# A change to a kernel

A Trainium2 kernel in Tile for eight cores. Each change is traced through the code before it is run; then its result is given, and at the end why.

## The inputs

From the reference program:

~~~python
kernel_name = 'mk_macaron_d1_jaxref_r8_867f2d'
_drawn_inputs = setup_float32
def setup_float32(seed: int=0):
    np.random.seed(seed)
    _w = jnp.asarray
    def _L0_attn_setup():
        import jax, jax.numpy as jnp
        import numpy as np
        B, L, D = (2, 256, 128)
        H, HD = (16, 64)
        LD = 32
        key = jax.random.key(0)
        ks = jax.random.split(key, 6)
        s = lambda fan_in: 1.0 / np.sqrt(fan_in)
        x_bld = jax.random.normal(ks[0], (B, L, D), dtype=jnp.float32)
        Wq = jax.random.normal(ks[1], (D, H, HD), dtype=jnp.float32) * s(D)
        Wkv_down = jax.random.normal(ks[2], (D, LD), dtype=jnp.float32) * s(D)
        Wk_up = jax.random.normal(ks[3], (LD, H, HD), dtype=jnp.float32) * s(LD)
        Wv_up = jax.random.normal(ks[4], (LD, H, HD), dtype=jnp.float32) * s(LD)
        Wout = jax.random.normal(ks[5], (H, HD, D), dtype=jnp.float32) * s(H * HD)
        return {'x_bld': x_bld, 'Wq': Wq, 'Wkv_down': Wkv_down, 'Wk_up': Wk_up, 'Wv_up': Wv_up, 'Wout': Wout}
    _L0_attn_in = _L0_attn_setup()
    def _L0_ffn_setup():
        import jax, jax.numpy as jnp
        import numpy as np
        INT4_QMAX = 7.0
        def simulate_quantize_int4(w):
            scale = jnp.max(jnp.abs(w)) / INT4_QMAX
            q = jnp.clip(jnp.round(w / scale), -8.0, 7.0)
            return q * scale
        key = jax.random.key(0)
        k_x, k_w, k_bias, k_a, k_b = jax.random.split(key, 5)
        d_in, features, rank = (128, 128, 16)
        x = jax.random.normal(k_x, (4, 1024, d_in), dtype=jnp.float32)
        kernel = jax.random.normal(k_w, (d_in, features), dtype=jnp.float32)
        bias = jax.random.normal(k_bias, (features,), dtype=jnp.float32)
        a = jax.random.normal(k_a, (d_in, rank), dtype=jnp.float32) * (1.0 / np.sqrt(d_in))
        b = jax.random.normal(k_b, (rank, features), dtype=jnp.float32) * 0.01
        return {'x': x, 'kernel': kernel, 'bias': bias, 'a': a, 'b': b}
    _L0_ffn_in = _L0_ffn_setup()
    _d = {'L0_attn_x_bld': _L0_attn_in['x_bld'], 'L0_attn_Wq': _L0_attn_in['Wq'], 'L0_attn_Wkv_down': _L0_attn_in['Wkv_down'], 'L0_attn_Wk_up': _L0_attn_in['Wk_up'], 'L0_attn_Wv_up': _L0_attn_in['Wv_up'], 'L0_attn_Wout': _L0_attn_in['Wout'], 'L0_ffn_kernel': _L0_ffn_in['kernel'], 'L0_ffn_bias': _L0_ffn_in['bias'], 'L0_ffn_a': _L0_ffn_in['a'], 'L0_ffn_b': _L0_ffn_in['b']}
    _x0 = _d['L0_attn_x_bld']
    _d['L0_attn_x_bld'] = jax.random.normal(jax.random.fold_in(jax.random.key(0), 1), (16, 512, 128), dtype=_x0.dtype)
    del _x0
    return _d
def setup_float32(seed=0):
    import zlib
    import numpy as np
    out = dict(_drawn_inputs(seed))
    spreads = {}
    factors = {'L0_ffn_a': 8.0, 'L0_ffn_b': 8.0}
    for name, (base, spread) in spreads.items():
        noise = np.random.default_rng([zlib.crc32(name.encode()), seed]).standard_normal(out[name].shape)
        drawn = base * np.exp(spread * noise) if base else spread * noise
        out[name] = jnp.asarray(drawn.astype(out[name].dtype))
    for name, factor in factors.items():
        out[name] = (out[name] * factor).astype(out[name].dtype)
    return out
def setup_inputs():
    return {k: jnp.asarray(v).astype(jnp.bfloat16) for k, v in setup_float32(0).items()}
~~~

## The kernel

This version passes the check below.

~~~python
import concourse.bass as bass
from concourse import mybir
from concourse.libnrt import PhysicalAddress, get_dma_mask_from_physical, logical_to_physical_core_id
BF = mybir.dt.bfloat16
F32 = mybir.dt.float32
ALU = mybir.AluOpType
ACTF = mybir.ActivationFunctionType
AX = mybir.AxisListType
NT = 8
MAGIC = 12582912.0
R7 = 0.14285714924335479736328125
def input_shard_spec():
    return {"L0_attn_x_bld": (("core_a", "core_b", "hbm"), None, None)}
def kernel(tc, ins, outs):
    nc = tc.nc
    out = outs[0]
    x = ins["L0_attn_x_bld"]
    Wq, Wkv = ins["L0_attn_Wq"], ins["L0_attn_Wkv_down"]
    Wk, Wv, Wo = ins["L0_attn_Wk_up"], ins["L0_attn_Wv_up"], ins["L0_attn_Wout"]
    kern, bias, la, lb = ins["L0_ffn_kernel"], ins["L0_ffn_bias"], ins["L0_ffn_a"], ins["L0_ffn_b"]
    V, S, G, PE = nc.vector, nc.scalar, nc.gpsimd, nc.tensor
    with tc.sbuf_pool(name="cst", bufs=1) as cst, \
         tc.sbuf_pool(name="wk", bufs=2) as wk, \
         tc.sbuf_pool(name="pp", bufs=6) as pp, \
         tc.psum_pool(name="ps", bufs=2) as ps, \
         tc.psum_pool(name="py", bufs=2) as py, \
         tc.psum_pool(name="pm", bufs=2) as pm:
        def m_tile(shape, dt, name):
            return pm.tile(shape, dt, name=name, tag="m")
        x_sb = cst.tile([128, NT, 128], BF, name="x_sb")
        xv = x.rearrange("b (t p) d -> p (b t) d", p=128)
        kern_sb = cst.tile([128, 128], BF, name="kern_sb")
        wq_sb = cst.tile([128, 8, 128], BF, name="wq_sb")
        wk_sb = cst.tile([32, 8, 128], BF, name="wk_sb")
        a_sb = cst.tile([128, 16], BF, name="a_sb")
        b_sb = cst.tile([16, 128], BF, name="b_sb")
        wkv_sb = cst.tile([128, 32], BF, name="wkv_sb")
        bias_bc = cst.tile([128, 128], BF, name="bias_bc")
        wv_sb = cst.tile([32, 8, 128], BF, name="wv_sb")
        wo_sb = cst.tile([128, 8, 128], BF, name="wo_sb")
        nc.sync.dma_start(out=kern_sb[:], in_=kern[:, :])
        S.dma_start(out=x_sb[:, 0:4, :], in_=xv[:, 0:4, :])
        nc.sync.dma_start(out=a_sb[:], in_=la[:, :])
        S.dma_start(out=wk_sb[:], in_=Wk.rearrange("c (p two) k -> c p (two k)", two=2))
        S.preload_act_table_set("natural_log_exp_and_others")
        nc.sync.dma_start(out=b_sb[:], in_=lb[:, :])
        nc.sync.dma_start(out=wq_sb[:], in_=Wq.rearrange("d (p two) k -> d p (two k)", two=2))
        nc.sync.dma_start(out=wkv_sb[:], in_=Wkv[:, :])
        nc.sync.dma_start(out=bias_bc[:], in_=bias.rearrange("(o f) -> o f", o=1).to_broadcast((128, 128)))
        nc.sync.dma_start(out=x_sb[:, 4:8, :], in_=xv[:, 4:8, :])
        nc.sync.dma_start(out=wv_sb[:], in_=Wv.rearrange("c (p two) k -> c p (two k)", two=2))
        nc.sync.dma_start(out=wo_sb[:], in_=Wo.rearrange("(p two) k o -> (two k) p o", two=2))
        ones = cst.tile([128, 128], BF, name="ones")
        ident = cst.tile([128, 128], BF, name="ident")
        cen = cst.tile([128, 128], BF, name="cen")
        wkT = cst.tile([128, 8, 2, 32], BF, name="wkT")
        wkvZ = cst.tile([128, 640], BF, name="wkvZ")
        eps = cst.tile([128, 1], F32, name="eps")
        mhalf = cst.tile([128, 4], F32, name="mhalf")
        v1 = cst.tile([128, NT, 33], BF, name="v1")
        wvT = cst.tile([128, 8, 128], BF, name="wvT")
        recv = cst.tile([128, 8, NT, 128], BF, name="recv")
        V.memset(ones[:], 1.0)
        G.memset(cen[:], -1.0 / 128)
        G.affine_select(out=ident[:], in_=ones[:], pattern=[[-1, 128]], base=0, channel_multiplier=1,
                        compare_op=ALU.is_equal, fill=0.0)
        G.affine_select(out=cen[:], in_=cen[:], pattern=[[-1, 128]], base=0, channel_multiplier=1,
                        compare_op=ALU.not_equal, fill=127.0 / 128)
        V.memset(wkT[:], 0.0)
        V.memset(wkvZ[:], 0.0)
        V.memset(eps[:], 1e-5)
        V.memset(v1[:], 1.0)
        V.memset(mhalf[:], -0.5)
        V.memset(wvT[:], 0.0)
        G.memset(recv[:, :, 6:8, :], 0.0)
        x1 = cst.tile([128, NT, 128], BF, name="x1")
        xpb = cst.tile([128, NT, 128], F32, name="xpb")
        x1nT = cst.tile([128, NT, 128], BF, name="x1nT")
        xT = cst.tile([128, NT, 128], BF, name="xT")
        latZ = cst.tile([128, NT, 4, 128], BF, name="latZ")
        qT = cst.tile([128, 2, 4, 512], BF, name="qT")
        r_all = cst.tile([128, NT, 16], F32, name="r_all")
        weff = cst.tile([128, 128], BF, name="weff")
        wc = cst.tile([128, 128], BF, name="wc")
        hb = cst.tile([128, 128], BF, name="hb")
        wqk = cst.tile([128, 4, 128], BF, name="wqk")
        wvo = cst.tile([128, 4, 128], BF, name="wvo")
        osb = cst.tile([128, NT, 128], BF, name="osb")
        def weights_quant():
            small = lambda n: cst.tile([128, 1], F32, name=n)
            amax = cst.tile([128, 1], BF, name="amax")
            V.tensor_reduce(out=amax[:], in_=kern_sb[:], axis=AX.X, op=ALU.max, apply_absolute_value=True)
            pa = m_tile([1, 128], BF, "pa")
            PE.transpose(pa[:], amax[:], ident[:])
            gmax = cst.tile([1, 1], BF, name="gmax")
            V.tensor_reduce(out=gmax[:], in_=pa[:], axis=AX.X, op=ALU.max)
            pg = m_tile([128, 1], F32, "pg")
            PE.matmul(pg[:], ones[0:1, :], gmax[:], start=True, stop=True)
            yield
            rg, gm, s0, e0, e1, scale = small("rg"), small("gm"), small("s0"), small("e0"), small("e1"), small("scale")
            rinv, d0, d1, nd, hs = small("rinv"), small("d0"), small("d1"), small("nd"), small("hs")
            q0 = cst.tile([128, 128], F32, name="q0")
            q1 = cst.tile([128, 128], F32, name="q1")
            V.tensor_copy(gm[:], pg[:])
            V.reciprocal(rg[:], pg[:])
            V.tensor_scalar(out=s0[:], in0=gm[:], scalar1=R7, scalar2=None, op0=ALU.mult)
            V.tensor_scalar(out=rinv[:], in0=rg[:], scalar1=7.0, scalar2=None, op0=ALU.mult)
            V.scalar_tensor_tensor(out=e0[:], in0=s0[:], scalar=-8.0, in1=gm[:], op0=ALU.mult, op1=ALU.add)
            V.tensor_scalar(out=q0[:], in0=kern_sb[:], scalar1=rinv[:], scalar2=384.0, op0=ALU.mult, op1=ALU.add)
            V.tensor_tensor(out=e1[:], in0=e0[:], in1=s0[:], op=ALU.add)
            V.tensor_scalar(out=q0[:], in0=q0[:], scalar1=-384.0, scalar2=None, op0=ALU.add)
            V.scalar_tensor_tensor(out=scale[:], in0=e1[:], scalar=R7, in1=s0[:], op0=ALU.mult, op1=ALU.add)
            V.scalar_tensor_tensor(out=d0[:], in0=scale[:], scalar=-8.0, in1=gm[:], op0=ALU.mult, op1=ALU.add)
            V.tensor_scalar(out=hs[:], in0=scale[:], scalar1=0.5, scalar2=None, op0=ALU.mult)
            V.tensor_tensor(out=d1[:], in0=d0[:], in1=scale[:], op=ALU.add)
            V.tensor_tensor(out=nd[:], in0=d1[:], in1=rg[:], op=ALU.mult)
            V.scalar_tensor_tensor(out=q1[:], in0=q0[:], scalar=nd[:], in1=q0[:], op0=ALU.mult, op1=ALU.add)
            V.tensor_scalar(out=q1[:], in0=q1[:], scalar1=MAGIC, scalar2=-MAGIC, op0=ALU.add, op1=ALU.add)
            V.tensor_scalar(out=q1[:], in0=q1[:], scalar1=-8.0, scalar2=7.0, op0=ALU.max, op1=ALU.min)
            yield
            pat = m_tile([16, 128], BF, "pat")
            PE.transpose(pat[:], a_sb[:], ident[:])
            aT = cst.tile([16, 128], BF, name="aT")
            S.mul(aT[:], pat[:], 0.5)
            pab = m_tile([128, 128], F32, "pab")
            PE.matmul(pab[:], aT[:], b_sb[:], start=True, stop=True)
            V.scalar_tensor_tensor(out=weff[:], in0=q1[:], scalar=hs[:], in1=pab[:], op0=ALU.mult, op1=ALU.add)
            yield
            pc = m_tile([128, 128], F32, "pc")
            PE.matmul(pc[:], cen[:], weff[:], start=True, stop=True)
            S.copy(wc[:], pc[:])
            yield
        def weights_qk():
            wqT = cst.tile([128, 8, 128], BF, name="wqT")
            pk = m_tile([128, 8, 32], BF, "pk")
            for i in range(8):
                PE.transpose(pk[:, i, :], wk_sb[:, i, :], ident[0:32, 0:32])
            S.copy(wkT[0:64, :, 0, :], pk[0:64, :, :])
            S.copy(wkT[64:128, :, 1, :], pk[64:128, :, :])
            yield
            for half in range(2):
                pt = m_tile([128, 4, 128], BF, "pt")
                for i in range(4):
                    PE.transpose(pt[:, i, :], wq_sb[:, half * 4 + i, :], ident[:])
                S.copy(wqT[:, half * 4:half * 4 + 4, :], pt[:])
                yield
            pw = m_tile([128, 8, 64], F32, "pw")
            for i in range(8):
                PE.matmul(pw[:, i, :], wqT[:, i, :], wkT[:, i, :, :], start=(i == 0), stop=(i == 7), skip_group_check=True)
            S.copy(wqk[:], pw[:].rearrange("p (g i) c -> p g (i c)", g=4))
            V.tensor_copy(wkvZ[:].rearrange("p (r z) -> p r z", z=160)[:, :, 0:32],
                          wkv_sb[:].unsqueeze(1).to_broadcast((128, 4, 32)))
            yield
        def weights_vo():
            pv = m_tile([128, 8, 32], BF, "pv")
            for i in range(8):
                PE.transpose(pv[:, i, :], wv_sb[:, i, :], ident[0:32, 0:32])
            for par in range(2):
                for hh in range(2):
                    V.tensor_copy(
                        wvT[hh * 64:hh * 64 + 64, par::2, par * 64 + hh * 32:par * 64 + hh * 32 + 32],
                        pv[hh * 64:hh * 64 + 64, par::2, :])
            yield
            po = m_tile([128, 4, 128], F32, "po")
            for i in range(8):
                PE.matmul(po[:, i // 2, :], wvT[:, i, :], wo_sb[:, i, :], start=(i == 0), stop=(i == 7),
                          skip_group_check=True)
            V.tensor_copy(wvo[:], po[:])
            yield
        def stats(src, n, fast):
            st = wk.tile([128, 4, 6], F32, name="st")
            mv = wk.tile([128, 4, 2], F32, name="mv")
            rs = wk.tile([128, 4], F32, name="rs")
            for i in range(n):
                V.bn_stats(out=st[:, i, :], in_=src[:, i, :])
            for i in range(n):
                V.bn_aggr(out=mv[:, i, :], in_=st[:, i, :])
            ve = wk.tile([128, 4], F32, name="ve")
            if fast:
                S.activation(ve[:, 0:n], mv[:, 0:n, 1], ACTF.Ln, bias=eps[:])
                S.activation(rs[:, 0:n], ve[:, 0:n], ACTF.Exp, scale=-0.5)
            else:
                G.tensor_scalar(out=ve[:, 0:n], in0=mv[:, 0:n, 1], scalar1=1e-5, scalar2=None, op0=ALU.add)
                G.tensor_tensor(out=rs[:, 0:n], in0=ve[:, 0:n], in1=mhalf[:, 0:n], op=ALU.pow)
            return mv, rs
        def norm(src, mv, rs, i, dst):
            V.tensor_scalar(out=dst, in0=src, scalar1=mv[:, i, 0:1], scalar2=rs[:, i:i + 1],
                            op0=ALU.subtract, op1=ALU.mult)
        rs1 = {}
        def raw(t0, n, on_act):
            cp = S.copy if on_act else V.tensor_copy
            mv, rs = stats(x_sb[:, t0:t0 + n, :], n, on_act)
            for i in range(n):
                rs1[t0 + i] = rs[:, i:i + 1]
            pt = m_tile([128, n, 128], BF, "ptx")
            for i in range(n):
                PE.transpose(pt[:, i, :], x_sb[:, t0 + i, :], ident[:])
            cp(xT[:, t0:t0 + n, :], pt[:])
            yield
        def bias_add(t0, n):
            G.tensor_tensor(out=xpb[:, t0:t0 + n, :], in0=x_sb[:, t0:t0 + n, :],
                            in1=hb[:].unsqueeze(1).to_broadcast((128, n, 128)), op=ALU.add)
        def front(t, on_act, act_rs):
            b, c0 = t // 4, (t % 4) * 128
            cp = S.copy if on_act else V.tensor_copy
            pf = m_tile([128, 128], F32, "pf")
            PE.matmul(pf[:], xT[:, t, :], wc[:], start=True, stop=True)
            V.scalar_tensor_tensor(out=x1[:, t, :], in0=pf[:], scalar=rs1[t], in1=xpb[:, t, :], op0=ALU.mult, op1=ALU.add)
            xn2 = wk.tile([128, 128], BF, name="xn2")
            mv, rs = stats(x1[:, t:t + 1, :], 1, act_rs)
            norm(x1[:, t, :], mv, rs, 0, xn2[:])
            yield
            pt2 = m_tile([128, 128], BF, "pt2")
            PE.transpose(pt2[:], xn2[:], ident[:])
            cp(x1nT[:, t, :], pt2[:])
            yield
            pl = m_tile([128, 4, 128], F32, "pl")
            for j in range(4):
                PE.matmul(pl[:, j, :], wkvZ[:, j * 128:j * 128 + 128], x1nT[:, t, :], start=(j == 0), stop=(j == 3),
                          skip_group_check=True)
            cp(latZ[:, t, :, :], pl[:])
            pq = m_tile([128, 4, 128], F32, "pq")
            for g in range(4):
                PE.matmul(pq[:, g, :], wqk[:, g, :], x1nT[:, t, :], start=(g == 0), stop=(g == 3), skip_group_check=True)
            V.tensor_copy(qT[:, b, :, c0:c0 + 128], pq[:])
            yield
            pvv = m_tile([128, 32], F32, "pvv")
            PE.matmul(pvv[:], x1nT[:, t, :], wkv_sb[:], start=True, stop=True)
            V.tensor_copy(v1[:, t, 0:32], pvv[:])
            yield
        def tail(t, yn, last):
            pt = m_tile([128, 4, 128], BF, "pty")
            for g in range(4):
                PE.transpose(pt[:, g, :], yn[:, g, :, :].rearrange("p a c -> p (a c)"), ident[:])
            ynT = wk.tile([128, 4, 128], BF, name="ynT")
            V.tensor_copy(ynT[:], pt[:])
            yield
            po = m_tile([128, 128], F32, "pox")
            for g in range(4):
                PE.matmul(po[:], ynT[:, g, :], wvo[:, g, :], start=(g == 0), stop=(g == 3))
            x2 = wk.tile([128, 1, 128], BF, name="x2")
            V.tensor_tensor(out=x2[:, 0, :], in0=po[:], in1=x1[:, t, :], op=ALU.add)
            yield
            x2b = wk.tile([128, 128], F32, name="x2b")
            pt3 = m_tile([128, 128], BF, "pt3")
            PE.transpose(pt3[:], x2[:, 0, :], ident[:])
            xT3 = wk.tile([128, 128], BF, name="xT3")
            mv, rs = stats(x2, 1, last)
            (S.copy if last else V.tensor_copy)(xT3[:], pt3[:])
            (V if last else G).tensor_tensor(out=x2b[:], in0=x2[:, 0, :], in1=hb[:], op=ALU.add)
            yield
            pf = m_tile([128, 128], F32, "pf3")
            PE.matmul(pf[:], xT3[:], wc[:], start=True, stop=True)
            V.scalar_tensor_tensor(out=osb[:, t, :], in0=pf[:], scalar=rs[:, 0:1], in1=x2b[:], op0=ALU.mult, op1=ALU.add)
            yield
        chunks = []
        for t in range(NT):
            for jp in range(2):
                kbs = [t % 4] + list(range(t % 4))
                for i, kb in enumerate(kbs):
                    chunks.append((t // 4, t % 4, jp, kb, i == 0, i == len(kbs) - 1))
        state = {}
        def emit_S(c):
            b, qt, jp, kb, first, last = c
            s = ps.tile([128, 2, 4, 128], F32, name="s")
            for jj in range(2):
                PE.matmul(s[:, jj, :, :], latZ[:, b * 4 + kb, jp * 2 + jj, :],
                          qT[:, b, :, qt * 128:qt * 128 + 128], start=True, stop=True)
            p = pp.tile([128, 2, 4, 128], BF, name="p")
            S.activation(p[:], s[:], ACTF.Exp, scale=0.125)
            if kb == qt:
                G.affine_select(out=p[:], in_=p[:], pattern=[[0, 8], [1, 128]], base=0, channel_multiplier=-1,
                                compare_op=ALU.is_ge, fill=0.0)
            return p
        def emit_AV(c, p):
            b, qt, jp, kb, first, last = c
            t = b * 4 + qt
            if first:
                state["y", t, jp] = py.tile([128, 4, 2, 33], F32, name="y")
                if jp == 0:
                    state["yn", t] = wk.tile([128, 4, 4, 32], BF, name="yn")
            y, yn = state["y", t, jp], state["yn", t]
            for g in range(4):
                for jj in range(2):
                    PE.matmul(y[:, g, jj, :], p[:, jj, g, :], v1[:, b * 4 + kb, :],
                              start=first and g == 0 and jj == 0, stop=last and g == 3 and jj == 1,
                              skip_group_check=True)
            if last:
                rr = r_all[:, t, jp * 8:jp * 8 + 8].rearrange("p (g j) -> p g j", g=4)
                V.reciprocal(rr, y[:, :, :, 32])
                V.tensor_tensor(out=yn[:, :, jp * 2:jp * 2 + 2, :], in0=y[:, :, :, 0:32],
                                in1=rr.unsqueeze(3).to_broadcast((128, 4, 2, 32)), op=ALU.mult)
                if jp == 1:
                    tails.append((t, tail(t, yn, t == NT - 1)))
        fronts, tails = [], []
        def step(q):
            while q:
                if next(q[0][1], 0) == 0:
                    t = q.pop(0)[0]
                    if q is tails:
                        finished(t)
                    continue
                return True
            return False
        def need(t):
            while any(tt == t for tt, _ in fronts):
                step(fronts)
        ov = out.rearrange("(r b) (t p) d -> p r (b t) d", r=8, p=128)
        def broadcast(i, t0, n):
            inc = cc.remote_dma_broadcast_einops(recv[:, :, t0:t0 + n, :], osb[:, t0:t0 + n, :],
                                                 remote_sem=cc.sems[i], repeat="R p t c -> S p R t c")
            cc.wait_inc(cc.sems[i], inc, acquire=[recv[:, :, t0:t0 + n, :]])
            for r in range(8):
                nc.sync.dma_start(out=ov[:, r, t0:t0 + n, :], in_=recv[:, r, t0:t0 + n, :])
        def finished(t):
            if t == 3:
                broadcast(0, 0, 4)
            if t == 5:
                broadcast(1, 4, 2)
        with tc.collective(replica_groups=[list(range(8))], shared_outs=[recv[:]], sems=4) as cc:
            S.mul(hb[:], bias_bc[:], 0.5)
            bias_add(0, 1)
            bias_add(1, 3)
            wq_g, qk_g, f0 = weights_quant(), weights_qk(), front(0, True, True)
            next(wq_g)
            for _ in raw(0, 4, True):
                pass
            next(wq_g)
            next(qk_g)
            next(wq_g)
            next(qk_g), next(qk_g)
            next(wq_g)
            for _ in range(3):
                next(f0, 0), next(qk_g, 0)
            for _ in f0:
                pass
            f1 = front(1, True, True)
            for _ in f1:
                pass
            fronts.append((-1, weights_vo()))
            fronts.append((2, front(2, False, False)))
            fronts.append((3, front(3, False, False)))
            bias_add(4, 4)
            fronts.append((-1, raw(4, 4, False)))
            for t in range(4, NT):
                fronts.append((t, front(t, False, False)))
            pend = []
            LAG = 2
            for i, c in enumerate(chunks):
                need(c[0] * 4 + c[1])
                p = emit_S(c)
                pend.append((c, p))
                if len(pend) > LAG:
                    emit_AV(*pend.pop(0))
                step(tails)
                step(fronts)
            while pend:
                emit_AV(*pend.pop(0))
                step(tails)
            while tails:
                step(tails)
            for arm in tc.SwitchCoreId([mybir.EngineType.Pool], n=128):
                rank = arm.logical % 8
                root = logical_to_physical_core_id(arm.logical - rank, trn_type="TRN2")
                me = arm.pa.phys
                for i, t in enumerate((6, 7)):
                    if rank:
                        pa = PhysicalAddress.from_phys(root)
                        cc.remote_dma(recv[:, rank, t, :], osb[:, t, :], remote_sem=cc.sems[2 + i], pid=pa.pnc,
                                      routing_id=pa.rid, dma_engine_mask=get_dma_mask_from_physical(me, root))
                    else:
                        total = sum(bin(get_dma_mask_from_physical(
                            logical_to_physical_core_id(arm.logical + r, trn_type="TRN2"), me)).count("1")
                            for r in range(1, 8))
                        G.tensor_copy(recv[:, 0, t, :], osb[:, t, :])
                        cc.wait_inc(cc.sems[2 + i], total, acquire=[recv[:, :, t, :]])
            for t in (6, 7):
                for r in range(0, 8, 2):
                    (nc.sync if r % 4 else S).dma_start(out=ov[:, r:r + 2, t, :], in_=recv[:, r:r + 2, t, :])
~~~

## The check

Each version is built for the chip and then run in the instruction-level simulator with its race detector on. The run must end, and the outputs must be finite and agree with the reference within bounds. A version can fail by a data race, a semaphore race, a deadlock, NaN or inf, wrong values, a read of memory that it has not written, or a refusal by the build. The simulator fills memory that was never written with NaN and refuses most reads of bytes that still belong to an earlier tile. Tile gives a tile its slot at its first write; tiles of one tag take their slots in the order in which the code first writes them, while other ready work may be reordered; a deadlock over slots is found when the kernel is built.

## Change 1, to the kernel above

~~~diff
--- before.py
+++ after.py
@@ -73,11 +73,16 @@
         V.memset(mhalf[:], -0.5)
         V.memset(wvT[:], 0.0)
         G.memset(recv[:, :, 6:8, :], 0.0)
+        warm = cst.tile([128, 512], BF, name="warm")
+        V.memset(warm[:], 0.0)
         x1 = cst.tile([128, NT, 128], BF, name="x1")
         xpb = cst.tile([128, NT, 128], F32, name="xpb")
         x1nT = cst.tile([128, NT, 128], BF, name="x1nT")
         xT = cst.tile([128, NT, 128], BF, name="xT")
         latZ = cst.tile([128, NT, 4, 128], BF, name="latZ")
+        lat4 = cst.tile([128, 4, 128], BF, name="lat4")
+        wkv4 = cst.tile([128, 4, 32], BF, name="wkv4")
+        V.memset(latZ[:, 4:8, :, :], 0.0)
         qT = cst.tile([128, 2, 4, 512], BF, name="qT")
         r_all = cst.tile([128, NT, 16], F32, name="r_all")
         weff = cst.tile([128, 128], BF, name="weff")
@@ -86,71 +91,59 @@
         wqk = cst.tile([128, 4, 128], BF, name="wqk")
         wvo = cst.tile([128, 4, 128], BF, name="wvo")
         osb = cst.tile([128, NT, 128], BF, name="osb")
-        def weights_quant():
-            small = lambda n: cst.tile([128, 1], F32, name=n)
-            amax = cst.tile([128, 1], BF, name="amax")
-            V.tensor_reduce(out=amax[:], in_=kern_sb[:], axis=AX.X, op=ALU.max, apply_absolute_value=True)
-            pa = m_tile([1, 128], BF, "pa")
-            PE.transpose(pa[:], amax[:], ident[:])
-            gmax = cst.tile([1, 1], BF, name="gmax")
-            V.tensor_reduce(out=gmax[:], in_=pa[:], axis=AX.X, op=ALU.max)
-            pg = m_tile([128, 1], F32, "pg")
-            PE.matmul(pg[:], ones[0:1, :], gmax[:], start=True, stop=True)
-            yield
-            rg, gm, s0, e0, e1, scale = small("rg"), small("gm"), small("s0"), small("e0"), small("e1"), small("scale")
-            rinv, d0, d1, nd, hs = small("rinv"), small("d0"), small("d1"), small("nd"), small("hs")
-            q0 = cst.tile([128, 128], F32, name="q0")
-            q1 = cst.tile([128, 128], F32, name="q1")
-            V.tensor_copy(gm[:], pg[:])
-            V.reciprocal(rg[:], pg[:])
-            V.tensor_scalar(out=s0[:], in0=gm[:], scalar1=R7, scalar2=None, op0=ALU.mult)
-            V.tensor_scalar(out=rinv[:], in0=rg[:], scalar1=7.0, scalar2=None, op0=ALU.mult)
-            V.scalar_tensor_tensor(out=e0[:], in0=s0[:], scalar=-8.0, in1=gm[:], op0=ALU.mult, op1=ALU.add)
-            V.tensor_scalar(out=q0[:], in0=kern_sb[:], scalar1=rinv[:], scalar2=384.0, op0=ALU.mult, op1=ALU.add)
-            V.tensor_tensor(out=e1[:], in0=e0[:], in1=s0[:], op=ALU.add)
-            V.tensor_scalar(out=q0[:], in0=q0[:], scalar1=-384.0, scalar2=None, op0=ALU.add)
-            V.scalar_tensor_tensor(out=scale[:], in0=e1[:], scalar=R7, in1=s0[:], op0=ALU.mult, op1=ALU.add)
-            V.scalar_tensor_tensor(out=d0[:], in0=scale[:], scalar=-8.0, in1=gm[:], op0=ALU.mult, op1=ALU.add)
-            V.tensor_scalar(out=hs[:], in0=scale[:], scalar1=0.5, scalar2=None, op0=ALU.mult)
-            V.tensor_tensor(out=d1[:], in0=d0[:], in1=scale[:], op=ALU.add)
-            V.tensor_tensor(out=nd[:], in0=d1[:], in1=rg[:], op=ALU.mult)
-            V.scalar_tensor_tensor(out=q1[:], in0=q0[:], scalar=nd[:], in1=q0[:], op0=ALU.mult, op1=ALU.add)
-            V.tensor_scalar(out=q1[:], in0=q1[:], scalar1=MAGIC, scalar2=-MAGIC, op0=ALU.add, op1=ALU.add)
-            V.tensor_scalar(out=q1[:], in0=q1[:], scalar1=-8.0, scalar2=7.0, op0=ALU.max, op1=ALU.min)
-            yield
-            pat = m_tile([16, 128], BF, "pat")
-            PE.transpose(pat[:], a_sb[:], ident[:])
-            aT = cst.tile([16, 128], BF, name="aT")
-            S.mul(aT[:], pat[:], 0.5)
-            pab = m_tile([128, 128], F32, "pab")
-            PE.matmul(pab[:], aT[:], b_sb[:], start=True, stop=True)
-            V.scalar_tensor_tensor(out=weff[:], in0=q1[:], scalar=hs[:], in1=pab[:], op0=ALU.mult, op1=ALU.add)
-            yield
-            pc = m_tile([128, 128], F32, "pc")
-            PE.matmul(pc[:], cen[:], weff[:], start=True, stop=True)
-            S.copy(wc[:], pc[:])
-            yield
-        def weights_qk():
-            wqT = cst.tile([128, 8, 128], BF, name="wqT")
-            pk = m_tile([128, 8, 32], BF, "pk")
-            for i in range(8):
-                PE.transpose(pk[:, i, :], wk_sb[:, i, :], ident[0:32, 0:32])
-            S.copy(wkT[0:64, :, 0, :], pk[0:64, :, :])
-            S.copy(wkT[64:128, :, 1, :], pk[64:128, :, :])
-            yield
-            for half in range(2):
-                pt = m_tile([128, 4, 128], BF, "pt")
-                for i in range(4):
-                    PE.transpose(pt[:, i, :], wq_sb[:, half * 4 + i, :], ident[:])
-                S.copy(wqT[:, half * 4:half * 4 + 4, :], pt[:])
-                yield
-            pw = m_tile([128, 8, 64], F32, "pw")
-            for i in range(8):
-                PE.matmul(pw[:, i, :], wqT[:, i, :], wkT[:, i, :, :], start=(i == 0), stop=(i == 7), skip_group_check=True)
-            S.copy(wqk[:], pw[:].rearrange("p (g i) c -> p g (i c)", g=4))
-            V.tensor_copy(wkvZ[:].rearrange("p (r z) -> p r z", z=160)[:, :, 0:32],
-                          wkv_sb[:].unsqueeze(1).to_broadcast((128, 4, 32)))
-            yield
+        def small(n):
+            return cst.tile([128, 1], F32, name=n)
+        def warm_up(n):
+            for _ in range(n):
+                pz = ps.tile([128, 2, 4, 128], F32, name="s")
+                PE.matmul(pz[:, 0, :, :], ident[:], warm[:], start=True, stop=True)
+        def stats(src, n, mv):
+            st = wk.tile([128, 4, 6], F32, name="st")
+            for i in range(n):
+                V.bn_stats(out=st[:, i, :], in_=src[:, i, :])
+            for i in range(n):
+                V.bn_aggr(out=mv[:, i, :], in_=st[:, i, :])
+        def rstd(mv, n, on_act):
+            ve = wk.tile([128, 4], F32, name="ve")
+            rs = wk.tile([128, 4], F32, name="rs")
+            if on_act:
+                S.activation(ve[:, 0:n], mv[:, 0:n, 1], ACTF.Ln, bias=eps[:])
+                S.activation(rs[:, 0:n], ve[:, 0:n], ACTF.Exp, scale=-0.5)
+            else:
+                G.tensor_scalar(out=ve[:, 0:n], in0=mv[:, 0:n, 1], scalar1=1e-5, scalar2=None, op0=ALU.add)
+                G.tensor_tensor(out=rs[:, 0:n], in0=ve[:, 0:n], in1=mhalf[:, 0:n], op=ALU.pow)
+            return rs
+        def new_mv():
+            return wk.tile([128, 4, 2], F32, name="mv")
+        def norm(src, mv, rs, i, dst):
+            V.tensor_scalar(out=dst, in0=src, scalar1=mv[:, i, 0:1], scalar2=rs[:, i:i + 1],
+                            op0=ALU.subtract, op1=ALU.mult)
+        def ffn_psum(t, w, xt):
+            pf = m_tile([128, 128], F32, "pf")
+            PE.matmul(pf[:], xt, w[:], start=True, stop=True)
+            return pf
+        def put_x1(t, pf, rs):
+            V.scalar_tensor_tensor(out=x1[:, t, :], in0=pf[:], scalar=rs, in1=xpb[:, t, :], op0=ALU.mult, op1=ALU.add)
+        def q_psum(t):
+            pq = m_tile([128, 4, 128], F32, "pq")
+            for g in range(4):
+                PE.matmul(pq[:, g, :], wqk[:, g, :], x1nT[:, t, :], start=(g == 0), stop=(g == 3), skip_group_check=True)
+            return pq
+        def lat_psum(t):
+            pl = m_tile([128, 4, 128], F32, "pl")
+            for j in range(4):
+                PE.matmul(pl[:, j, :], wkvZ[:, j * 128:j * 128 + 128], x1nT[:, t, :], start=(j == 0), stop=(j == 3),
+                          skip_group_check=True)
+            return pl
+        def v_proj(t):
+            pvv = m_tile([128, 32], F32, "pvv")
+            PE.matmul(pvv[:], x1nT[:, t, :], wkv_sb[:], start=True, stop=True)
+            V.tensor_copy(v1[:, t, 0:32], pvv[:])
+        def q_cols(t):
+            return qT[:, t // 4, :, (t % 4) * 128:(t % 4) * 128 + 128]
+        def bias_add(t0, n):
+            G.tensor_tensor(out=xpb[:, t0:t0 + n, :], in0=x_sb[:, t0:t0 + n, :],
+                            in1=hb[:].unsqueeze(1).to_broadcast((128, n, 128)), op=ALU.add)
         def weights_vo():
             pv = m_tile([128, 8, 32], BF, "pv")
             for i in range(8):
@@ -167,66 +160,53 @@
                           skip_group_check=True)
             V.tensor_copy(wvo[:], po[:])
             yield
-        def stats(src, n, fast):
-            st = wk.tile([128, 4, 6], F32, name="st")
-            mv = wk.tile([128, 4, 2], F32, name="mv")
-            rs = wk.tile([128, 4], F32, name="rs")
-            for i in range(n):
-                V.bn_stats(out=st[:, i, :], in_=src[:, i, :])
-            for i in range(n):
-                V.bn_aggr(out=mv[:, i, :], in_=st[:, i, :])
-            ve = wk.tile([128, 4], F32, name="ve")
-            if fast:
-                S.activation(ve[:, 0:n], mv[:, 0:n, 1], ACTF.Ln, bias=eps[:])
-                S.activation(rs[:, 0:n], ve[:, 0:n], ACTF.Exp, scale=-0.5)
-            else:
-                G.tensor_scalar(out=ve[:, 0:n], in0=mv[:, 0:n, 1], scalar1=1e-5, scalar2=None, op0=ALU.add)
-                G.tensor_tensor(out=rs[:, 0:n], in0=ve[:, 0:n], in1=mhalf[:, 0:n], op=ALU.pow)
-            return mv, rs
-        def norm(src, mv, rs, i, dst):
-            V.tensor_scalar(out=dst, in0=src, scalar1=mv[:, i, 0:1], scalar2=rs[:, i:i + 1],
-                            op0=ALU.subtract, op1=ALU.mult)
-        rs1 = {}
-        def raw(t0, n, on_act):
-            cp = S.copy if on_act else V.tensor_copy
-            mv, rs = stats(x_sb[:, t0:t0 + n, :], n, on_act)
-            for i in range(n):
-                rs1[t0 + i] = rs[:, i:i + 1]
-            pt = m_tile([128, n, 128], BF, "ptx")
-            for i in range(n):
-                PE.transpose(pt[:, i, :], x_sb[:, t0 + i, :], ident[:])
-            cp(xT[:, t0:t0 + n, :], pt[:])
-            yield
-        def bias_add(t0, n):
-            G.tensor_tensor(out=xpb[:, t0:t0 + n, :], in0=x_sb[:, t0:t0 + n, :],
-                            in1=hb[:].unsqueeze(1).to_broadcast((128, n, 128)), op=ALU.add)
-        def front(t, on_act, act_rs):
-            b, c0 = t // 4, (t % 4) * 128
-            cp = S.copy if on_act else V.tensor_copy
-            pf = m_tile([128, 128], F32, "pf")
-            PE.matmul(pf[:], xT[:, t, :], wc[:], start=True, stop=True)
-            V.scalar_tensor_tensor(out=x1[:, t, :], in0=pf[:], scalar=rs1[t], in1=xpb[:, t, :], op0=ALU.mult, op1=ALU.add)
-            xn2 = wk.tile([128, 128], BF, name="xn2")
-            mv, rs = stats(x1[:, t:t + 1, :], 1, act_rs)
-            norm(x1[:, t, :], mv, rs, 0, xn2[:])
-            yield
-            pt2 = m_tile([128, 128], BF, "pt2")
-            PE.transpose(pt2[:], xn2[:], ident[:])
-            cp(x1nT[:, t, :], pt2[:])
-            yield
-            pl = m_tile([128, 4, 128], F32, "pl")
+        def raw4():
+            mv = new_mv()
+            stats(x_sb[:, 4:8, :], 4, mv)
+            state["rs4"] = rstd(mv, 4, False)
+            pt = m_tile([128, 4, 128], BF, "ptx")
+            for i in range(4):
+                PE.transpose(pt[:, i, :], x_sb[:, 4 + i, :], ident[:])
+            V.tensor_copy(xT[:, 4:8, :], pt[:])
+            yield
+        def front1():
+            rs = state["rs4"]
+            mvs = []
+            for t in range(4, 8):
+                put_x1(t, ffn_psum(t, wc, xT[:, t, :]), rs[:, t - 4:t - 3])
+                yield
+            for t0 in (4, 6):
+                mv = new_mv()
+                stats(x1[:, t0:t0 + 2, :], 2, mv)
+                mvs.append((mv, rstd(mv, 2, False)))
+                yield
+            xn2 = wk.tile([128, 4, 128], BF, name="xn4")
+            for t in range(4, 8):
+                mv, rs2 = mvs[(t - 4) // 2]
+                norm(x1[:, t, :], mv, rs2, (t - 4) % 2, xn2[:, t - 4, :])
+                if t % 2:
+                    yield
+            pt2 = m_tile([128, 4, 128], BF, "pt2")
+            for i in range(4):
+                PE.transpose(pt2[:, i, :], xn2[:, i, :], ident[:])
+            V.tensor_copy(x1nT[:, 4:8, :], pt2[:])
+            yield
+            xf = x1nT[:, 4:8, :].rearrange("p t c -> p (t c)")
+            pl = m_tile([128, 512], F32, "pl4")
+            PE.matmul(pl[:], wkv4[:].rearrange("p r c -> p (r c)"), xf, start=True, stop=True)
+            V.tensor_copy(lat4[:], pl[:].rearrange("p (t c) -> p t c", t=4))
             for j in range(4):
-                PE.matmul(pl[:, j, :], wkvZ[:, j * 128:j * 128 + 128], x1nT[:, t, :], start=(j == 0), stop=(j == 3),
-                          skip_group_check=True)
-            cp(latZ[:, t, :, :], pl[:])
-            pq = m_tile([128, 4, 128], F32, "pq")
+                nc.sync.dma_start(out=latZ[32 * j:32 * j + 32, 4:8, j, :], in_=lat4[32 * j:32 * j + 32, :, :])
+            yield
             for g in range(4):
-                PE.matmul(pq[:, g, :], wqk[:, g, :], x1nT[:, t, :], start=(g == 0), stop=(g == 3), skip_group_check=True)
-            V.tensor_copy(qT[:, b, :, c0:c0 + 128], pq[:])
-            yield
-            pvv = m_tile([128, 32], F32, "pvv")
-            PE.matmul(pvv[:], x1nT[:, t, :], wkv_sb[:], start=True, stop=True)
-            V.tensor_copy(v1[:, t, 0:32], pvv[:])
+                pq = m_tile([128, 512], F32, "pq4")
+                PE.matmul(pq[:], wqk[:, g, :], xf, start=True, stop=True)
+                V.tensor_copy(qT[:, 1, g, :], pq[:])
+                yield
+            pvv = m_tile([128, 4, 32], F32, "pvv4")
+            for i in range(4):
+                PE.matmul(pvv[:, i, :], x1nT[:, 4 + i, :], wkv_sb[:], start=(i == 0), stop=(i == 3), skip_group_check=True)
+            V.tensor_copy(v1[:, 4:8, 0:32], pvv[:])
             yield
         def tail(t, yn, last):
             pt = m_tile([128, 4, 128], BF, "pty")
@@ -240,17 +220,18 @@
                 PE.matmul(po[:], ynT[:, g, :], wvo[:, g, :], start=(g == 0), stop=(g == 3))
             x2 = wk.tile([128, 1, 128], BF, name="x2")
             V.tensor_tensor(out=x2[:, 0, :], in0=po[:], in1=x1[:, t, :], op=ALU.add)
+            mv = new_mv()
+            stats(x2, 1, mv)
+            rs = rstd(mv, 1, last)
             yield
             x2b = wk.tile([128, 128], F32, name="x2b")
             pt3 = m_tile([128, 128], BF, "pt3")
             PE.transpose(pt3[:], x2[:, 0, :], ident[:])
             xT3 = wk.tile([128, 128], BF, name="xT3")
-            mv, rs = stats(x2, 1, last)
-            (S.copy if last else V.tensor_copy)(xT3[:], pt3[:])
+            V.tensor_copy(xT3[:], pt3[:])
             (V if last else G).tensor_tensor(out=x2b[:], in0=x2[:, 0, :], in1=hb[:], op=ALU.add)
             yield
-            pf = m_tile([128, 128], F32, "pf3")
-            PE.matmul(pf[:], xT3[:], wc[:], start=True, stop=True)
+            pf = ffn_psum(t, wc, xT3[:])
             V.scalar_tensor_tensor(out=osb[:, t, :], in0=pf[:], scalar=rs[:, 0:1], in1=x2b[:], op0=ALU.mult, op1=ALU.add)
             yield
         chunks = []
@@ -302,64 +283,165 @@
                     continue
                 return True
             return False
-        def need(t):
-            while any(tt == t for tt, _ in fronts):
-                step(fronts)
         ov = out.rearrange("(r b) (t p) d -> p r (b t) d", r=8, p=128)
         def broadcast(i, t0, n):
             inc = cc.remote_dma_broadcast_einops(recv[:, :, t0:t0 + n, :], osb[:, t0:t0 + n, :],
                                                  remote_sem=cc.sems[i], repeat="R p t c -> S p R t c")
             cc.wait_inc(cc.sems[i], inc, acquire=[recv[:, :, t0:t0 + n, :]])
-            for r in range(8):
-                nc.sync.dma_start(out=ov[:, r, t0:t0 + n, :], in_=recv[:, r, t0:t0 + n, :])
+            for t in range(t0, t0 + n):
+                nc.sync.dma_start(out=ov[:, :, t, :], in_=recv[:, :, t, :])
         def finished(t):
             if t == 3:
                 broadcast(0, 0, 4)
             if t == 5:
                 broadcast(1, 4, 2)
         with tc.collective(replica_groups=[list(range(8))], shared_outs=[recv[:]], sems=4) as cc:
+          with tc.manual_schedule(engines={mybir.EngineType.PE, mybir.EngineType.Activation, mybir.EngineType.DVE}):
+            amax = cst.tile([128, 1], BF, name="amax")
+            V.tensor_reduce(out=amax[:], in_=kern_sb[:], axis=AX.X, op=ALU.max, apply_absolute_value=True)
+            pa = m_tile([1, 128], BF, "pa")
+            PE.transpose(pa[:], amax[:], ident[:])
+            gmax = cst.tile([1, 1], BF, name="gmax")
+            V.tensor_reduce(out=gmax[:], in_=pa[:], axis=AX.X, op=ALU.max)
+            pg = m_tile([128, 1], F32, "pg")
+            PE.matmul(pg[:], ones[0:1, :], gmax[:], start=True, stop=True)
             S.mul(hb[:], bias_bc[:], 0.5)
             bias_add(0, 1)
             bias_add(1, 3)
-            wq_g, qk_g, f0 = weights_quant(), weights_qk(), front(0, True, True)
-            next(wq_g)
-            for _ in raw(0, 4, True):
-                pass
-            next(wq_g)
-            next(qk_g)
-            next(wq_g)
-            next(qk_g), next(qk_g)
-            next(wq_g)
-            for _ in range(3):
-                next(f0, 0), next(qk_g, 0)
-            for _ in f0:
-                pass
-            f1 = front(1, True, True)
-            for _ in f1:
-                pass
-            fronts.append((-1, weights_vo()))
-            fronts.append((2, front(2, False, False)))
-            fronts.append((3, front(3, False, False)))
+            rg, gm, s0, e0, e1, scale = small("rg"), small("gm"), small("s0"), small("e0"), small("e1"), small("scale")
+            rinv, d0, d1, nd, hs = small("rinv"), small("d0"), small("d1"), small("nd"), small("hs")
+            q0 = cst.tile([128, 128], F32, name="q0")
+            q1 = cst.tile([128, 128], F32, name="q1")
+            V.tensor_copy(gm[:], pg[:])
+            V.reciprocal(rg[:], pg[:])
+            V.tensor_scalar(out=s0[:], in0=gm[:], scalar1=R7, scalar2=None, op0=ALU.mult)
+            V.tensor_scalar(out=rinv[:], in0=rg[:], scalar1=7.0, scalar2=None, op0=ALU.mult)
+            V.scalar_tensor_tensor(out=e0[:], in0=s0[:], scalar=-8.0, in1=gm[:], op0=ALU.mult, op1=ALU.add)
+            V.tensor_scalar(out=q0[:], in0=kern_sb[:], scalar1=rinv[:], scalar2=384.0, op0=ALU.mult, op1=ALU.add)
+            V.tensor_tensor(out=e1[:], in0=e0[:], in1=s0[:], op=ALU.add)
+            mv0 = new_mv()
+            stats(x_sb[:, 0:1, :], 1, mv0)
+            rs0 = rstd(mv0, 1, True)
+            V.scalar_tensor_tensor(out=scale[:], in0=e1[:], scalar=R7, in1=s0[:], op0=ALU.mult, op1=ALU.add)
+            V.tensor_scalar(out=q0[:], in0=q0[:], scalar1=-384.0, scalar2=None, op0=ALU.add)
+            V.scalar_tensor_tensor(out=d0[:], in0=scale[:], scalar=-8.0, in1=gm[:], op0=ALU.mult, op1=ALU.add)
+            V.tensor_scalar(out=hs[:], in0=scale[:], scalar1=0.5, scalar2=None, op0=ALU.mult)
+            V.tensor_tensor(out=d1[:], in0=d0[:], in1=scale[:], op=ALU.add)
+            V.tensor_tensor(out=nd[:], in0=d1[:], in1=rg[:], op=ALU.mult)
+            xn0 = cst.tile([128, 128], BF, name="xn0")
+            norm(x_sb[:, 0, :], mv0, rs0, 0, xn0[:])
+            V.scalar_tensor_tensor(out=q1[:], in0=q0[:], scalar=nd[:], in1=q0[:], op0=ALU.mult, op1=ALU.add)
+            pat = m_tile([16, 128], BF, "pat")
+            PE.transpose(pat[:], a_sb[:], ident[:])
+            aT = cst.tile([16, 128], BF, name="aT")
+            S.mul(aT[:], pat[:], 0.5)
+            pk = m_tile([128, 8, 32], BF, "pk")
+            for i in range(8):
+                PE.transpose(pk[:, i, :], wk_sb[:, i, :], ident[0:32, 0:32])
+            S.copy(wkT[0:64, :, 0, :], pk[0:64, :, :])
+            S.copy(wkT[64:128, :, 1, :], pk[64:128, :, :])
+            wqT = cst.tile([128, 8, 128], BF, name="wqT")
+            for half in range(2):
+                pt = ps.tile([128, 4, 128], BF, name="ptq", tag="s")
+                for i in range(4):
+                    PE.transpose(pt[:, i, :], wq_sb[:, half * 4 + i, :], ident[:])
+                S.copy(wqT[:, half * 4:half * 4 + 4, :], pt[:])
+            pab = m_tile([128, 128], F32, "pab")
+            PE.matmul(pab[:], aT[:], b_sb[:], start=True, stop=True)
+            V.tensor_scalar(out=q1[:], in0=q1[:], scalar1=MAGIC, scalar2=-MAGIC, op0=ALU.add, op1=ALU.add)
+            pt = ps.tile([128, 4, 128], BF, name="ptx", tag="s")
+            PE.transpose(pt[:, 0, :], xn0[:], ident[:])
+            for i in range(1, 4):
+                PE.transpose(pt[:, i, :], x_sb[:, i, :], ident[:])
+            S.copy(xT[:, 0:4, :], pt[:])
+            V.tensor_scalar(out=q1[:], in0=q1[:], scalar1=-8.0, scalar2=7.0, op0=ALU.max, op1=ALU.min)
+            pw = ps.tile([128, 8, 64], F32, name="pw", tag="s")
+            for i in range(8):
+                PE.matmul(pw[:, i, :], wqT[:, i, :], wkT[:, i, :, :], start=(i == 0), stop=(i == 7), skip_group_check=True)
+            V.scalar_tensor_tensor(out=weff[:], in0=q1[:], scalar=hs[:], in1=pab[:], op0=ALU.mult, op1=ALU.add)
+            pf0 = ffn_psum(0, weff, xT[:, 0, :])
+            V.tensor_tensor(out=x1[:, 0, :], in0=pf0[:], in1=xpb[:, 0, :], op=ALU.add)
+            pc = m_tile([128, 128], F32, "pc")
+            PE.matmul(pc[:], cen[:], weff[:], start=True, stop=True)
+            S.copy(wc[:], pc[:])
+            S.copy(wqk[:], pw[:].rearrange("p (g i) c -> p g (i c)", g=4))
+            mva = new_mv()
+            stats(x1[:, 0:1, :], 1, mva)
+            rsa = rstd(mva, 1, True)
+            V.tensor_copy(wkvZ[:].rearrange("p (r z) -> p r z", z=160)[:, :, 0:32],
+                          wkv_sb[:].unsqueeze(1).to_broadcast((128, 4, 32)))
+            mv1 = new_mv()
+            stats(x_sb[:, 1:4, :], 3, mv1)
+            rs1 = rstd(mv1, 3, True)
+            xn2 = cst.tile([128, 4, 128], BF, name="xn2")
+            norm(x1[:, 0, :], mva, rsa, 0, xn2[:, 0, :])
+            pt2 = m_tile([128, 128], BF, "pt2")
+            PE.transpose(pt2[:], xn2[:, 0, :], ident[:])
+            S.copy(x1nT[:, 0, :], pt2[:])
+            pf1 = ffn_psum(1, wc, xT[:, 1, :])
+            put_x1(1, pf1, rs1[:, 0:1])
+            pq = q_psum(0)
+            S.copy(q_cols(0)[:, 0:2, :], pq[:, 0:2, :])
+            V.tensor_copy(q_cols(0)[:, 2:4, :], pq[:, 2:4, :])
+            pl = lat_psum(0)
+            S.copy(latZ[:, 0, 0:2, :], pl[:, 0:2, :])
+            V.tensor_copy(latZ[:, 0, 2:4, :], pl[:, 2:4, :])
+            p_0 = emit_S(chunks[0])
+            mvb = new_mv()
+            stats(x1[:, 1:2, :], 1, mvb)
+            rsb = rstd(mvb, 1, True)
+            p_1 = emit_S(chunks[1])
+            norm(x1[:, 1, :], mvb, rsb, 0, xn2[:, 1, :])
+            v_proj(0)
+            pt2 = m_tile([128, 128], BF, "pt2")
+            PE.transpose(pt2[:], xn2[:, 1, :], ident[:])
+            V.tensor_copy(x1nT[:, 1, :], pt2[:])
+            for t in (2, 3):
+                put_x1(t, ffn_psum(t, wc, xT[:, t, :]), rs1[:, t - 1:t])
+            pq = q_psum(1)
+            S.copy(q_cols(1)[:, 0:2, :], pq[:, 0:2, :])
+            V.tensor_copy(q_cols(1)[:, 2:4, :], pq[:, 2:4, :])
+            pl = lat_psum(1)
+            S.copy(latZ[:, 1, 0:2, :], pl[:, 0:2, :])
+            V.tensor_copy(latZ[:, 1, 2:4, :], pl[:, 2:4, :])
+            mvc = new_mv()
+            stats(x1[:, 2:4, :], 2, mvc)
+            rsc = rstd(mvc, 2, False)
+            v_proj(1)
+            def front0(t):
+                norm(x1[:, t, :], mvc, rsc, t - 2, xn2[:, t, :])
+                yield
+                pt2 = m_tile([128, 128], BF, "pt2")
+                PE.transpose(pt2[:], xn2[:, t, :], ident[:])
+                V.tensor_copy(x1nT[:, t, :], pt2[:])
+                yield
+                V.tensor_copy(q_cols(t), q_psum(t)[:])
+                yield
+                V.tensor_copy(latZ[:, t, :, :], lat_psum(t)[:])
+                v_proj(t)
+                yield
+            V.tensor_copy(wkv4[:], wkv_sb[:].unsqueeze(1).to_broadcast((128, 4, 32)))
             bias_add(4, 4)
-            fronts.append((-1, raw(4, 4, False)))
-            for t in range(4, NT):
-                fronts.append((t, front(t, False, False)))
-            pend = []
-            LAG = 2
-            for i, c in enumerate(chunks):
+            fronts += [(2, front0(2)), (-1, weights_vo()), (3, front0(3)), (-1, raw4()), (4, front1())]
+            def need(t):
+                while any(tt >= 0 and tt <= t for tt, _ in fronts):
+                    step(fronts)
+            pend = [(chunks[0], p_0), (chunks[1], p_1)]
+            LAG = 3
+            for c in chunks[2:]:
                 need(c[0] * 4 + c[1])
                 p = emit_S(c)
                 pend.append((c, p))
+                step(tails)
+                step(fronts)
                 if len(pend) > LAG:
                     emit_AV(*pend.pop(0))
-                step(tails)
-                step(fronts)
             while pend:
                 emit_AV(*pend.pop(0))
                 step(tails)
             while tails:
                 step(tails)
-            for arm in tc.SwitchCoreId([mybir.EngineType.Pool], n=128):
+          for arm in tc.SwitchCoreId([mybir.EngineType.Pool], n=128):
                 rank = arm.logical % 8
                 root = logical_to_physical_core_id(arm.logical - rank, trn_type="TRN2")
                 me = arm.pa.phys
@@ -372,8 +454,8 @@
                         total = sum(bin(get_dma_mask_from_physical(
                             logical_to_physical_core_id(arm.logical + r, trn_type="TRN2"), me)).count("1")
                             for r in range(1, 8))
-                        G.tensor_copy(recv[:, 0, t, :], osb[:, t, :])
-                        cc.wait_inc(cc.sems[2 + i], total, acquire=[recv[:, :, t, :]])
-            for t in (6, 7):
-                for r in range(0, 8, 2):
-                    (nc.sync if r % 4 else S).dma_start(out=ov[:, r:r + 2, t, :], in_=recv[:, r:r + 2, t, :])
+                        cc.wait_inc(cc.sems[2 + i], total, acquire=[recv[:, 1:8, t, :]])
+          for t in (6, 7):
+                nc.sync.dma_start(out=ov[:, 0, t, :], in_=osb[:, t, :])
+          for t in (6, 7):
+                nc.sync.dma_start(out=ov[:, 1:8, t, :], in_=recv[:, 1:8, t, :])
~~~

### Trace

1. The diff, hunk by hunk.
 - Constants: new `warm` [128,512], memset; `lat4`, `wkv4` declared; `latZ[:, 4:8]` zeroed on V.
 - `weights_quant` and `weights_qk` removed as generators; helpers `small`, `warm_up`, `stats`, `rstd`, `new_mv`, `ffn_psum`, `put_x1`, `q_psum`, `lat_psum`, `v_proj`, `q_cols` come in. `weights_vo` stays.
 - `raw`/`front` become `raw4` and `front1` (tiles 4 to 7 together; `latZ` filled by four DMAs from `lat4`).
 - `tail`: stats moved into its second stage; tag "pf" replaced inside shared tag "m".
 - `need` moves and now takes `0 <= tt <= t`; broadcast stores go per t.
 - Body: a manual schedule for PE, ACT and DVE, straight-line prologue, chunks 0 and 1 emitted early, new `fronts` order, LAG 3, AV after the steps.
 - Ending: rank 0's own rows are stored from `osb`; `recv[:, 1:8]` is waited for and stored.

2. PSUM. "s" is 2*4*128*4 = 4096 bytes, two banks, times 2 is 4 banks; "y" 4*2*33*4 = 1056 bytes, one bank, times 2; "m" at most 2048 bytes, times 2. The total is 8 banks, and the new "s" users `ptq`, `ptx`, `pw` are at most 2048 bytes. It fits.

3. Does a prologue slot close a cycle while three engines keep program order? Tag "m": pa, pg, pat, pk, pab, pf0, pc, pt2, pf1, pq, pl. Each needs the tile two before released: pat needs pa (read by `gmax`), pk needs pg (read into gm, rg), pab needs pat (`S.mul(aT...)`), pf0 needs pk (two S copies), pc needs pab (weff), pt2 needs pf0 (x1), pf1 needs pc (`S.copy(wc...)`), pq needs pt2, pl needs pf1. Every releasing read is written earlier. Tag "s": ptq, ptq, ptx, pw, then chunks 0 and 1, which need ptx and pw, both copied out by S above them. No cycle.

4. wk tiles "mv" and "rs", two slots: 0, a, 1, b, c. The third needs mv0/rs0, last read by the norm into xn0, earlier. rsb needs rsa, read by the norm into `xn2[:, 0]`, earlier. rsc finds both slots free: rsb is read by the norm into `xn2[:, 1]` and rs1 last read by `put_x1(3...)`, both earlier. That closes the prologue; the loop's allocations follow in step 8.

5. Prologue values. xn0 is fully normalised and multiplied by `weff` without centring or rs; tiles 1 to 3 use raw x with `wc` and rs1. `rs1[:, t - 1:t]` for t=2 is column 1, which is tile 2. hb, xpb, wkvZ and wqk each have a writer above their reads. `latZ[:, 0..3]` is written whole per tile; 4 to 7 are zeroed first and the four DMAs fill partitions 32j to 32j+31 from the replicated projection of `wkv4`. Consistent.

6. The loop now matters, since generators fix the code order. Chunk counts: t=0 has indices 0,1; t=1 has 2 to 5; t=2 has 6 to 11; t=3 has 12 to 19. `pend` starts with 0 and 1, and `if len(pend) > LAG` with LAG 3 comes after the steps. `fronts` is front0(2) with 4 yields, weights_vo with 2, front0(3), raw4, front1.
 - Index 2: pend has 3, no AV; front0(2) norm.
 - Index 3: front0(2) pt2; AV(0).
 - Index 4: front0(2) q; AV(1). Chunk 1 is t=0, jp=1, last, so `tails.append((t, tail(t, yn, ...)))` queues tail 0.
 - Index 5: `step(tails)` runs tail 0 stage 1 (pty, ynT); `step(fronts)` runs front0(2) lat and v_proj; AV(2).
 For indices 2 to 5, `need(1)` finds labels 2, -1, 3, -1, 4, none within 0..1, so it advances nothing.

7. Index 6, t=2. `need(2)` still finds label 2, because an exhausted generator is popped only on its next call. `step(fronts)` gets 0 from front0(2), pops it, continues to weights_vo and runs that to its first yield: the pv transposes and the wvT copies. It returns True, and no label in 0..2 remains, so `need` ends. After emit_S(6), `step(tails)` runs tail 0 stage 2: `PE.matmul(po[:], ynT[:, g, :], wvo[:, g, :], ...)`. Who has written wvo? Its only writer is `V.tensor_copy(wvo[:], po[:])`, in the second stage of weights_vo. That stage is reached by `step(fronts)`, the line after `step(tails)` in the same trip. So the code reads wvo one call before it writes it. Could an earlier route have run that stage? The generator is advanced only through `step(fronts)`, called once per trip from index 2 plus once in `need(2)`: calls at 2, 3, 4, 5 go to front0(2), the one inside `need(2)` gives stage 1, the next gives stage 2. No other line writes wvo; its declaration in cst has no memset. Dependencies follow code order, so the later copy is ordered after the read as a write after a read, never before it. Manual scheduling also keeps PE's order. The read meets bytes nobody has written on all cores.

8. Remaining places. mv/rs in the loop: tail 0 takes the slots of mvb and rs1 at index 6; rsc's last reader, the norm of front0(3), runs at index 7; tail 1 allocates at index 10, raw4 at 11 (tail 0's rs was read at 8), tail 2 at 16, front1 pairs at 16 and 17. The pair at 17 takes tail 2's rs slot, read at 18, while its own reader is the norm at 19, so Pool only waits. No cycle is found. At the end, `recv[:, 1:8]` is acquired after `total` increments and slot 0 is not read for t=6,7, since `osb` serves it; that holds.

9. Weighing: the slots and prologue close. The read of `wvo` in tail 0 before its only write is certain on every schedule, since it is fixed by the code's own sequence, and it precedes any comparison of outputs. The expectation is a failure as a read of unwritten memory; NaN reaching the output would be the same fault seen later.

Verdict before the run: it reads memory that it has not written, or goes out of bounds (chance of passing: 4 in 100).

### Result

The version read memory that it had not written, or went out of bounds.

~~~text
concourse.bass_interp.WorkerFailure: Worker process crashed during simulation: 1 (exit code 1), 2 (exit code 1), 3 (exit code 1), 4 (exit code 1), 5 (exit code 1), 6 (exit code 1), 7 (exit code 1), 8 (exit code 1)
Worker 1 raised RuntimeError: Attempt to read data for sbuf tensor wvo_173 (id: 40) accessed memory that's uninitialized
(The other workers' errors are in this exception's `raised`, and on stderr.)
~~~

## Trying a fix

Step 7 found this fault: the uninitialized `wvo_173` is the `wvo` read by tail 0 at index 6, one call before `weights_vo` writes it. The repair queues `weights_vo` first. That pulls both statistics pairs ahead of tail 2, whose third `mv` write would then wait for a later norm, so the pairs get their own tags.

~~~diff
--- before.py
+++ after.py
@@ -104,7 +104,7 @@
             for i in range(n):
                 V.bn_aggr(out=mv[:, i, :], in_=st[:, i, :])
-        def rstd(mv, n, on_act):
+        def rstd(mv, n, on_act, rs_name="rs"):
             ve = wk.tile([128, 4], F32, name="ve")
-            rs = wk.tile([128, 4], F32, name="rs")
+            rs = wk.tile([128, 4], F32, name=rs_name)
             if on_act:
                 S.activation(ve[:, 0:n], mv[:, 0:n, 1], ACTF.Ln, bias=eps[:])
@@ -177,7 +177,7 @@
                 yield
             for t0 in (4, 6):
-                mv = new_mv()
+                mv = wk.tile([128, 4, 2], F32, name="mvp")
                 stats(x1[:, t0:t0 + 2, :], 2, mv)
-                mvs.append((mv, rstd(mv, 2, False)))
+                mvs.append((mv, rstd(mv, 2, False, "rsp")))
                 yield
             xn2 = wk.tile([128, 4, 128], BF, name="xn4")
@@ -423,5 +423,5 @@
             V.tensor_copy(wkv4[:], wkv_sb[:].unsqueeze(1).to_broadcast((128, 4, 32)))
             bias_add(4, 4)
-            fronts += [(2, front0(2)), (-1, weights_vo()), (3, front0(3)), (-1, raw4()), (4, front1())]
+            fronts += [(-1, weights_vo()), (2, front0(2)), (3, front0(3)), (-1, raw4()), (4, front1())]
             def need(t):
                 while any(tt >= 0 and tt <= t for tt, _ in fronts):
~~~

The two stages of `weights_vo` now run at indices 2 and 3, and tail 0 reads `wvo` at 6. The pairs run at 14 and 15, tail 2 allocates at 16, and the pair norms follow at 16 and 17; two slots under separate tags hold both pairs, so no cycle remains there. The added space is 128 bytes a partition. The remaining risk is a fault in the batched second half or the ending that the crash hid. Chance of passing: 84 in 100.

The patched version passed the check.

The pass confirms that the first read of `wvo` now follows its write; the patched version was not run on a chip. The patch cures the fault and gives up only the head start of `front0(2)` over `weights_vo()`. Every tile keeps its batching, LAG 3 and the order of the steps. The separate tags for the pairs rest on the recount of trips: no run had the new order without them, so their need is not proven.

## Why change 1 failed

The deciding rule comes from the code and from how dependencies are traced: a write that is traced after a read can only be ordered behind it. No memset covers `wvo`.

Before the change `weights_vo()` headed `fronts`: its stages ran at trips 0 and 1, and the first read came at trip 4. On a chip (not run), the code shows that tile 0 would be projected with whatever bytes `wvo` held, so the harm is real.

The trace in hindsight. The forecast was right. Step 7 decided it, with step 6's trip counts; recounted, they hold.

Step 1 is false in one detail: "tag "pf" replaced inside shared tag "m"". No tag "pf" exists; in `tail` the tile named "pf3" became "pf", and both carry tag "m".

Step 3's list of tag "m" is incomplete: after the first `pl` the prologue also takes `pvv`, `pt2`, `pf` for tiles 2 and 3, `pq`, `pl` and `pvv`. Each of these tiles is also read out before the tile two places later is written, so the finding of no cycle stands.

Step 8's indices recount correctly for the failing version: raw4 at 11, tail 1 at 10, tail 2 and the first front1 pair at 16. Those of raw4 and front1 move with the order of `fronts`, so the patched version needed a new count.

A deadlock over slots is found when the kernel is built, and the failing version reached the simulator, so the slot findings of steps 3, 4 and 8 hold. That run stopped before the ending, so its message does not settle the `recv` finding of step 8; the patched version has the same ending and passed. No second fault was named.

To carry over. When interleaved generators are reordered or their step rate changes, count by hand the trip at which each shared weight is written and the trip at which another generator first reads it, including the order of the step calls within one trip.
